# A change to a kernel

A Trainium2 kernel in Tile for eight cores. Each change is traced through the code before it is run; then its result is given, and at the end why.

## The inputs

From the reference program:

~~~python
kernel_name = 'mk_conv_seq_d2_conv_nchw512_f4ee38'
~~~

The reference program's inputs, by name, type and shape, before any split over the cores:

~~~text
x: bfloat16 [8, 512, 32, 32]
L0_conv_gn_weight: bfloat16 [512]
L0_conv_gn_bias: bfloat16 [512]
L0_conv_w_qkv: bfloat16 [1536, 512]
L0_conv_b_qkv: bfloat16 [1536]
L0_conv_w_proj: bfloat16 [512, 512]
L0_conv_b_proj: bfloat16 [512]
L1_conv_gamma: bfloat16 [512]
L1_conv_beta: bfloat16 [512]
L1_conv_q_w: bfloat16 [512, 512]
L1_conv_q_b: bfloat16 [512]
L1_conv_k_w: bfloat16 [512, 512]
L1_conv_k_b: bfloat16 [512]
L1_conv_v_w: bfloat16 [512, 512]
L1_conv_v_b: bfloat16 [512]
L1_conv_p_w: bfloat16 [512, 512]
L1_conv_p_b: bfloat16 [512]
~~~

## The kernel

This version passes the check below.

~~~python
from collections import deque
from contextlib import ExitStack
from concourse import bass, mybir
from concourse.libnrt import PhysicalAddress, logical_to_physical_core_id
from concourse.kernels.custom_comms.operand import get_peer_info
ET = mybir.EngineType
AF = mybir.ActivationFunctionType
OP = mybir.AluOpType
BF = mybir.dt.bfloat16
F32 = mybir.dt.float32
I32 = mybir.dt.int32
T = 1024
C = 512
LIM_LO = 2.0 ** -40
LIM_HI = 2.0 ** 40
def input_shard_spec():
    eight = ("core_a", "core_b", "hbm")
    return {"x": (eight, None, None, None), "L0_conv_w_proj": (eight, None), "L1_conv_k_w": (None, eight), "L1_conv_p_w": (eight, None)}
def make_identity(nc, t):
    nc.gpsimd.memset(t, 1.0)
    nc.gpsimd.affine_select(out=t, in_=t, pattern=[[-1, 128]], compare_op=OP.is_equal, fill=0.0, base=0, channel_multiplier=1)
def make_blocks(nc, t, size, value):
    n = 128 // size
    v = t.rearrange("p (g i) -> p g i", i=size)
    nc.gpsimd.memset(t, value)
    nc.gpsimd.affine_select(out=v, in_=v, pattern=[[-size, n], [0, size]], compare_op=OP.is_ge, fill=0.0, base=0, channel_multiplier=1)
    nc.gpsimd.affine_select(out=v, in_=v, pattern=[[size, n], [0, size]], compare_op=OP.is_ge, fill=0.0, base=size - 1, channel_multiplier=-1)
def kernel(tc, ins, outs):
    nc = tc.nc
    out = outs[0]
    ov = out.rearrange("b (ct p) h w -> p b ct (h w)", p=128)
    x_d = ins["x"].rearrange("b (ct p) h w -> p (b ct) (h w)", p=128)
    CH = 256
    NCH = T // CH
    with ExitStack() as es:
        const = es.enter_context(tc.tile_pool(name="const", bufs=1))
        work = es.enter_context(tc.tile_pool(name="work", bufs=1))
        pp = es.enter_context(tc.tile_pool(name="pp", bufs=4))
        pc = es.enter_context(tc.tile_pool(name="pc", bufs=2))
        small = es.enter_context(tc.tile_pool(name="small", bufs=4))
        psS = es.enter_context(tc.tile_pool(name="psS", bufs=3, space=bass.MemoryType.PSUM))
        psM = es.enter_context(tc.tile_pool(name="psM", bufs=2, space=bass.MemoryType.PSUM))
        es.enter_context(tc.manual_schedule(engines={ET.PE, ET.DVE, ET.Activation}))
        x = work.tile([128, 4, T], BF, name="x")
        for ct in range(4):
            (nc.sync if ct % 2 == 0 else nc.scalar).dma_start(out=x[:, ct], in_=x_d[:, ct])
        bq = ins["L0_conv_b_qkv"].rearrange("(hp h2 three j) -> three hp h2 j", h2=2, three=3, j=64)
        GW, GB, BQ, BP, GAM, BET, QB, VB2, PB, BV = range(10)
        names = {GW: "L0_conv_gn_weight", GB: "L0_conv_gn_bias", BP: "L0_conv_b_proj", GAM: "L1_conv_gamma", BET: "L1_conv_beta",
                 QB: "L1_conv_q_b", VB2: "L1_conv_v_b", PB: "L1_conv_p_b"}
        rows_a = const.tile([12, 128], BF, name="rows_a")
        rows_b = const.tile([28, 128], BF, name="rows_b")
        def load_vec(eng, i):
            dst = rows_a[4 * i:4 * i + 4, :] if i < 3 else rows_b[4 * i - 12:4 * i - 8, :]
            if i in names:
                eng.dma_start(out=dst, in_=ins[names[i]].rearrange("(a b) -> a b", b=128))
            else:
                eng.dma_start(out=dst.rearrange("a (h2 j) -> a h2 j", h2=2), in_=bq[0 if i == BQ else 2])
        load_vec(nc.sync, GW)
        load_vec(nc.sync, GB)
        load_vec(nc.sync, BQ)
        wr = work.tile([128, 4, C], BF, name="wr")
        nc.sync.dma_start(out=wr[:], in_=ins["L0_conv_w_qkv"].rearrange("(h x) c -> x h c", x=192)[0:128, 0:4])
        own = work.tile([128, C], BF, name="own")
        ownp = work.tile([64, C], BF, name="ownp")
        pid = nc.sync.partition_id()
        wown = ins["L0_conv_w_qkv"]
        nc.sync.dma_start(out=own[0:64], in_=wown[bass.ds(pid * 192 + 128, 64), :])
        nc.sync.dma_start(out=own[64:128], in_=wown[bass.ds((pid // 2) * 192 + (pid % 2) * 64 + 768, 64), :])
        nc.sync.dma_start(out=ownp[:], in_=ins["L0_conv_w_proj"][:, :])
        warm = const.tile([128, 512], BF, name="warm")
        nc.vector.memset(warm[:], 0.0)
        warmx = const.tile([128, 1], F32, name="warmx")
        nc.scalar.activation(warmx[:], warm[:, 0:1], AF.Exp)
        ident = const.tile([128, 128], BF, name="ident")
        make_identity(nc, ident[:])
        m16 = const.tile([128, 128], F32, name="m16")
        make_blocks(nc, m16[:], 16, 1.0 / 16)
        mhalf = const.tile([128, 4], F32, name="mhalf")
        nc.gpsimd.memset(mhalf[:], -0.5)
        m64 = const.tile([128, 128], F32, name="m64")
        make_blocks(nc, m64[:], 64, 1.0 / 64 / T)
        ones = const.tile([128, 128], BF, name="ones")
        nc.gpsimd.memset(ones[:], 1.0)
        mine = const.tile([128, 640], BF, name="mine")
        nc.gpsimd.memset(mine[:, 512:640], 0.0)
        vt = [work.tile([128, 8, 65], BF, name=f"vt{i}") for i in range(8)]
        for sb in range(8):
            nc.gpsimd.memset(vt[sb][:, :, 64:65], 1.0)
        def spin(n):
            ps = psS.tile([128, 512], F32, tag="S", name="spin")
            for i in range(n):
                nc.tensor.matmul(ps[:], lhsT=warm[:, 0:128], rhs=warm[:], start=True, stop=True)
        mine_a = work.tile([128, 4, 192], BF, name="mine_a", tag="r_L1_conv_q_w")
        every_a = work.tile([128, 8, 4 * 192], BF, name="every_a")
        ea = every_a[:].rearrange("p r (ct i) -> p r ct i", i=192)
        wT = [work.tile([128, 4, C], BF, name=f"wT{k}") for k in range(2)]
        wpT = work.tile([128, 4, C], BF, name="wpT")
        def flip_w(hp):
            ps = psS.tile([128, 2, 4, 128], BF, tag="S", name="tps")
            for e in range(2):
                for ct in range(4):
                    nc.tensor.transpose(ps[:, e, ct], wr[:, 2 * hp + e, ct * 128:(ct + 1) * 128], ident[:])
            def evac():
                for k in range(2):
                    nc.scalar.copy(wT[k][:, :, hp * 128:hp * 128 + 128].rearrange("p ct (e j) -> p e ct j", e=2), ps[:, :, :, 64 * k:64 * k + 64])
            return evac
        def flip_own():
            ps = psS.tile([128, 4, 192], BF, tag="S", name="ops")
            for ct in range(4):
                nc.tensor.transpose(ps[:, ct, 0:128], own[:, ct * 128:(ct + 1) * 128], ident[:])
                nc.tensor.transpose(ps[:, ct, 128:192], ownp[:, ct * 128:(ct + 1) * 128], ident[:64, :64])
            nc.scalar.copy(mine_a[:], ps[:])
        def gather_a():
            with tc.collective(replica_groups=[list(range(8))], shared_outs=[every_a[:]], sems=1) as cg:
                cg.remote_dma_broadcast_einops(every_a[:], mine_a[:].rearrange("p a b -> p (a b)"), remote_sem=cg.sems[0], repeat="R p f -> S p R f")
                cg.wait_inc(cg.sems[0], 16, acquire=[every_a[:]])
            for k in range(2):
                nc.gpsimd.tensor_copy(wT[k][:, :, 256:512].rearrange("p ct (h i) -> p ct h i", h=4),
                                      ea.rearrange("p (h k) ct i -> p k ct h i", k=2)[:, k, :, :, 64:128])
            nc.gpsimd.tensor_copy(wpT[:].rearrange("p ct (r i) -> p ct r i", r=8), ea[:, :, :, 128:192].rearrange("p r ct i -> p ct r i"))
        def affine(st, w, b):
            g = psM.tile([128, 4, 2], F32, tag="m", name="gps")
            gf = g[:].rearrange("p a b -> p (a b)")
            nc.tensor.matmul(gf, lhsT=m16[:], rhs=st[:].rearrange("p a b -> p (a b)"), start=True, stop=True)
            nc.tensor.transpose(vps[:], rows_a[:], ident[:12, :12])
            var = small.tile([128, 4], F32, name="var")
            gs = small.tile([128, 4, 2], F32, name="gs")
            nc.vector.tensor_copy(gs[:], g[:])
            nc.vector.tensor_tensor(var[:], gs[:, :, 0], gs[:, :, 0], OP.mult)
            nc.vector.tensor_tensor(var[:], gs[:, :, 1], var[:], OP.subtract)
            rs = small.tile([128, 4], F32, name="rs")
            nc.vector.tensor_scalar(var[:], in0=var[:], scalar1=0.0, scalar2=1e-5, op0=OP.max, op1=OP.add)
            nc.gpsimd.tensor_tensor(rs[:], var[:], mhalf[:, 0:4], OP.pow)
            late()
            flip_own()
            spin(4)
            nc.vector.tensor_copy(va[:].rearrange("p a b -> p (a b)"), vps[:])
            a = small.tile([128, 4], F32, name="a_g1")
            d = small.tile([128, 4], F32, name="d_g1")
            mw = small.tile([128, 4], F32, name="mw")
            nc.vector.tensor_tensor(mw[:], gs[:, :, 0], w, OP.mult)
            nc.vector.tensor_tensor(a[:], rs[:], w, OP.mult)
            nc.vector.tensor_tensor(d[:], rs[:], mw[:], OP.mult)
            nc.vector.tensor_tensor(d[:], b, d[:], OP.subtract)
            return a, d
        st1 = const.tile([128, 4, 2], F32, name="st1")
        junk = work.tile([128, T], BF, name="junk")
        va = const.tile([128, 3, 4], F32, name="va")
        vps = psM.tile([128, 12], BF, tag="m", name="vps")
        nc.scalar.activation(junk[:], x[:, 1], AF.Identity, scale=1.0 / T, accum_out=st1[:, 1, 0:1])
        nc.scalar.activation(junk[:], x[:, 1], AF.Square, scale=1.0 / 32, accum_out=st1[:, 1, 1:2])
        half3 = small.tile([128, 2], F32, name="half3")
        nc.scalar.activation(junk[:, 0:512], x[:, 3, 0:512], AF.Identity, scale=1.0 / T, accum_out=half3[:, 0:1])
        nc.scalar.activation(junk[:, 0:512], x[:, 3, 0:512], AF.Square, scale=1.0 / 32, accum_out=half3[:, 1:2])
        bs = {ct: small.tile([128, 2, 6], F32, name=f"bs{ct}") for ct in (0, 2, 3)}
        ag = {ct: small.tile([128, 2], F32, name=f"ag{ct}") for ct in (0, 2, 3)}
        m2 = small.tile([128, 1], F32, name="m2")
        def bn(ct, k):
            nc.vector.bn_stats(bs[ct][:, k], x[:, ct, k * 512:(k + 1) * 512])
        def agg(ct):
            nc.vector.bn_aggr(ag[ct][:], bs[ct][:].rearrange("p a b -> p (a b)"))
        def moments(ct):
            nc.vector.tensor_copy(st1[:, ct, 0:1], ag[ct][:, 0:1])
            nc.vector.scalar_tensor_tensor(st1[:, ct, 1:2], in0=ag[ct][:, 0:1], scalar=ag[ct][:, 0:1], in1=ag[ct][:, 1:2], op0=OP.mult, op1=OP.add)
        bn(0, 0)
        bn(0, 1)
        bn(2, 0)
        agg(0)
        bn(2, 1)
        moments(0)
        nc.vector.bn_stats(bs[3][:, 0], x[:, 3, 512:1024])
        agg(2)
        nc.vector.bn_aggr(ag[3][:], bs[3][:, 0])
        moments(2)
        nc.vector.scalar_tensor_tensor(m2[:], in0=ag[3][:, 0:1], scalar=ag[3][:, 0:1], in1=ag[3][:, 1:2], op0=OP.mult, op1=OP.add)
        nc.vector.scalar_tensor_tensor(st1[:, 3, 0:1], in0=ag[3][:, 0:1], scalar=0.5, in1=half3[:, 0:1], op0=OP.mult, op1=OP.add)
        nc.vector.scalar_tensor_tensor(st1[:, 3, 1:2], in0=m2[:], scalar=0.5, in1=half3[:, 1:2], op0=OP.mult, op1=OP.add)
        spin(12)
        flip_w(0)()
        late = flip_w(1)
        a1, d1 = affine(st1, va[:, GW], va[:, GB])
        gather_a()
        wks = work.tile([128, 4, 64], BF, name="wks")
        wps = work.tile([64, C], BF, name="wps")
        def load_w(name):
            t = work.tile([128, 4, C], BF, name="r_" + name)
            nc.sync.dma_start(out=t[:], in_=ins[name].rearrange("(ot p) c -> p ot c", p=128))
            return t
        for i in (BET, GAM, QB, VB2, BV, BP, PB):
            load_vec(nc.sync, i)
        w_qr = load_w("L1_conv_q_w")
        nc.sync.dma_start(out=wks[:], in_=ins["L1_conv_k_w"].rearrange("(ot p) c -> p ot c", p=128))
        nc.sync.dma_start(out=wps[:], in_=ins["L1_conv_p_w"][:, :])
        w_vr = load_w("L1_conv_v_w")
        h = work.tile([128, 4, T], BF, name="h")
        for th in range(2):
            cols = slice(th * 512, (th + 1) * 512)
            for ct in range(3):
                nc.vector.tensor_scalar(h[:, ct, cols], in0=x[:, ct, cols], scalar1=a1[:, ct:ct + 1], scalar2=d1[:, ct:ct + 1], op0=OP.mult, op1=OP.add)
            nc.scalar.activation(h[:, 3, cols], x[:, 3, cols], AF.Identity, scale=a1[:, 3:4], bias=d1[:, 3:4])
        q = [work.tile([128, T], BF, name=f"q{i}") for i in range(4)]
        k_ = [work.tile([128, T], BF, name=f"k{i}") for i in range(4)]
        aT = work.tile([128, 8, C], BF, name="aT")
        a_ = work.tile([128, 4, T], BF, name="a_")
        rall = const.tile([128, 72], F32, name="rall")
        rl0 = rall[:, 0:64].rearrange("p (a b) -> p a b", b=4)
        rl1 = rall[:, 64:72].rearrange("p (a b) -> p a b", b=2)
        def g_qk(hp, w, th):
            dst = (q if w == 0 else k_)[hp]
            ps = psM.tile([128, 512], F32, tag="m", name="qps")
            for ct in range(4):
                nc.tensor.matmul(ps[:], lhsT=wT[w][:, ct, hp * 128:(hp + 1) * 128], rhs=h[:, ct, th * 512:(th + 1) * 512], start=ct == 0, stop=ct == 3)
                if ct < 3:
                    yield
            if w == 1 and hp == 0:
                nc.scalar.copy(dst[:, th * 512:(th + 1) * 512], ps[:])
            elif w == 1:
                nc.vector.tensor_copy(dst[:, th * 512:(th + 1) * 512], ps[:])
            else:
                nc.vector.tensor_scalar(dst[:, th * 512:(th + 1) * 512], in0=ps[:], scalar1=va[:, BQ, hp:hp + 1], scalar2=None, op0=OP.add)
        def g_v(sb):
            ps = psM.tile([128, 512], F32, tag="m", name="vps2")
            for ct in range(4):
                nc.tensor.matmul(ps[:], lhsT=h[:, ct, sb * 128:(sb + 1) * 128], rhs=ea[:, :, ct, 0:64], start=ct == 0, stop=ct == 3)
                if ct < 3:
                    yield
            nc.vector.tensor_copy(vt[sb][:, :, 0:64], ps[:].rearrange("p (a b) -> p a b", b=64))
        def score(g):
            hp, th, sb = g // 16, g % 16 // 8, g % 8
            if g % 8 == 0:
                P[hp, th] = pp.tile([128, 2, 8, 512], BF, tag="P", name="P")
            S = psS.tile([128, 2, 512], F32, tag="S", name="S")
            for e in range(2):
                nc.tensor.matmul(S[:, e], lhsT=k_[hp][64 * e:64 * e + 64, sb * 128:(sb + 1) * 128],
                                 rhs=q[hp][64 * e:64 * e + 64, th * 512:(th + 1) * 512], start=True, stop=True)
            nc.scalar.activation(P[hp, th][:, :, sb], S[:], AF.Exp, scale=0.125)
        def g_av(hp, e, half):
            head = 2 * hp + e
            ps = psM.tile([128, 4, 65], F32, tag="m", name="avps")
            for i in range(4):
                for sb in range(8):
                    nc.tensor.matmul(ps[:, i], lhsT=P[hp, half][:, e, sb, i * 128:(i + 1) * 128], rhs=vt[sb][:, head], start=sb == 0, stop=sb == 7)
                if i < 3:
                    yield
            r = rl0[:, 2 * head + half]
            nc.vector.reciprocal(r, ps[:, :, 64])
            nc.vector.tensor_tensor(aT[:, half * 4:half * 4 + 4, head * 64:head * 64 + 64], ps[:, :, 0:64],
                                    r.unsqueeze(2).broadcast_to([128, 4, 64]), OP.mult)
        P = {}
        qk_half = lambda *a: list(g_qk(*a))
        v_proj = lambda *a: list(g_v(*a))
        attend = lambda *a: list(g_av(*a))
        def flip(hp, half, act=False):
            tp = psM.tile([128, 512], BF, tag="m", name="atp")
            for i in range(4):
                nc.tensor.transpose(tp[:, i * 128:(i + 1) * 128], aT[:, half * 4 + i, hp * 128:(hp + 1) * 128], ident[:])
            (nc.scalar.copy if act else nc.vector.tensor_copy)(a_[:, hp, half * 512:(half + 1) * 512], tp[:])
        every = work.tile([128, 8, 640], BF, name="every")
        M_t = work.tile([128, 4, C], BF, name="M", tag="wr")
        M = [M_t[:, 0:2], M_t[:, 2:4]]
        brow = const.tile([1, 2, C], BF, name="brow")
        vec = const.tile([128, 7, 4], F32, name="vec")
        vecb = const.tile([128, 7, 4], BF, name="vecb")
        raw = const.tile([128, 2, 4, 64], BF, name="raw")
        wpsT = const.tile([128, 4, 64], BF, name="wpsT")
        def vectors():
            ps = psM.tile([128, 28], BF, tag="m", name="vps2")
            nc.tensor.transpose(ps[:], rows_b[:], ident[:28, :28])
            nc.vector.tensor_copy(vec[:].rearrange("p a b -> p (a b)"), ps[:])
            nc.vector.tensor_copy(vecb[:].rearrange("p a b -> p (a b)"), ps[:])
        def col(i):
            return vec[:, i - 3]
        def colb(i, ct):
            return vecb[:, i - 3, ct:ct + 1]
        def flip_p():
            ps = psM.tile([128, 4, 64], BF, tag="m", name="pps")
            for mt in range(4):
                nc.tensor.transpose(ps[:, mt], wps[:, mt * 128:(mt + 1) * 128], ident[:64, :64])
            nc.vector.tensor_copy(wpsT[:], ps[:])
        def g_fold(i, l, r):
            ps = psM.tile([128, 4, 64], F32, tag="m", name="fps")
            for cb in range(4):
                for ot in range(4):
                    nc.tensor.matmul(ps[:, cb], lhsT=l[:, ot, cb * 128:(cb + 1) * 128], rhs=r[:, ot], start=ot == 0, stop=ot == 3)
                if cb % 2 == 0:
                    yield
            nc.vector.tensor_copy(raw[:, i], ps[:])
            nc.vector.tensor_tensor(mine[:, 256 * i:256 * i + 256].rearrange("p (a b) -> p a b", b=64), ps[:],
                                    col(GAM).unsqueeze(2).broadcast_to([128, 4, 64]), OP.mult)
        def fold_bias():
            ps = psM.tile([1, 2, 64], F32, tag="m", name="rps")
            for i, (b, w) in enumerate(((QB, wks), (VB2, wpsT))):
                for ct in range(4):
                    nc.tensor.matmul(ps[:, i], lhsT=colb(b, ct), rhs=w[:, ct], start=ct == 0, stop=False)
                for ct in range(4):
                    nc.tensor.matmul(ps[:, i], lhsT=colb(BET, ct), rhs=raw[:, i, ct], start=False, stop=ct == 3)
            nc.vector.tensor_copy(mine[0:1, 512:640], ps[:].rearrange("p a b -> p (a b)"))
        def gather():
            with tc.collective(replica_groups=[list(range(8))], shared_outs=[every[:]], sems=1) as cg:
                cg.remote_dma_broadcast_einops(every[:], mine[:], remote_sem=cg.sems[0], repeat="R p f -> S p R f")
                cg.wait_inc(cg.sems[0], 16, acquire=[every[:]])
        b0 = const.tile([128, 4], F32, name="b0")
        b1 = const.tile([128, 4], F32, name="b1")
        ub = const.tile([128, 4], F32, name="ub")
        def carried():
            ps = psM.tile([128, 4], F32, tag="m", name="bps")
            for ob in range(4):
                for ct in range(4):
                    nc.tensor.matmul(ps[:, ob:ob + 1], lhsT=wpT[:, ct, ob * 128:(ob + 1) * 128], rhs=colb(BV, ct), start=ct == 0, stop=ct == 3)
            nc.vector.tensor_tensor(b0[:], ps[:], col(BP), OP.add)
        def spread():
            for i in range(2):
                nc.gpsimd.tensor_copy(M[i][:].rearrange("p ct (r i) -> p r ct i", i=64), every[:, :, 128 * i:128 * i + 128].rearrange("p r (ct i) -> p r ct i", i=64))
            nc.gpsimd.tensor_copy(brow[:].rearrange("p b (r i) -> p r b i", i=64), every[0:1, :, 512:640].rearrange("p r (b i) -> p r b i", i=64))
        def gathered_bias():
            ps = psM.tile([128, 2, 4], F32, tag="m", name="gbps")
            for i in range(2):
                for cb in range(4):
                    nc.tensor.matmul(ps[:, i, cb:cb + 1], lhsT=brow[:, i, cb * 128:(cb + 1) * 128], rhs=ones[0:1, 0:1], start=True, stop=True)
            nc.vector.tensor_tensor(ub[:], ps[:, 0], col(GAM), OP.mult)
            nc.vector.tensor_tensor(b1[:], ps[:, 1], col(PB), OP.add)
        for w in range(2):
            qk_half(0, w, 0)
        qk_half(0, 1, 1)
        qk = lambda *a: ("b", lambda: g_qk(*a))
        vp = lambda sb: ("b", lambda: g_v(sb))
        av = lambda *a: ("b", lambda: g_av(*a))
        fl = lambda hp, half: ("s", lambda: flip(hp, half))
        def publish():
            fold_bias()
            gather()
            spread()
        order = deque([
            qk(0, 0, 1), vp(0), vp(1), vp(2), vp(3), vp(4), qk(1, 0, 0), qk(1, 1, 0), vp(5), qk(1, 1, 1), vp(6), vp(7), qk(1, 0, 1),
            av(0, 0, 0), av(0, 1, 0), qk(2, 0, 0), qk(2, 1, 0), av(0, 0, 1), fl(0, 0), av(0, 1, 1), qk(2, 1, 1),
            av(1, 0, 0), fl(0, 1), ("s", vectors), qk(2, 0, 1), av(1, 1, 0), av(1, 0, 1), fl(1, 0), qk(3, 0, 0), ("s", flip_p), qk(3, 1, 0), av(1, 1, 1), ("f", lambda: g_fold(0, w_qr, wks)), qk(3, 1, 1),
            av(2, 0, 0), fl(1, 1), qk(3, 0, 1), ("f", lambda: g_fold(1, w_vr, wpsT)), av(2, 1, 0), av(2, 0, 1), fl(2, 0), ("s", publish), av(2, 1, 1), fl(2, 1),
            av(3, 0, 0), av(3, 1, 0), ("s", carried)])
        smalls, folds, state = deque(), deque(), dict(now=None, done=0, fresh=True)
        def step():
            while state["now"] is None:
                if not order:
                    return False
                kind, f = order.popleft()
                if kind == "s":
                    smalls.append(f)
                elif kind == "f":
                    folds.append(f)
                else:
                    state.update(now=f(), done=0)
            if next(state["now"], 0) is None:
                state["done"] += 1
            else:
                state.update(now=None, fresh=False)
            return True
        quota, spent = 0.0, 0
        total = sum({"b": 4, "f": 2, "s": 0}[kind] for kind, _ in order)
        for g0 in range(0, 64, 3):
            for g in range(g0, min(g0 + 3, 64)):
                score(g)
                quota += 70 / 30 if g < 30 else (total - 70) / 34
            state["fresh"] = True
            if folds and (state["now"] is None or state["done"] <= 1):
                list(folds.popleft()())
                spent += 2
            while spent < quota and step():
                spent += 1
                if smalls and state["now"] is not None and state["fresh"] and state["done"] <= 1:
                    smalls.popleft()()
            if smalls and (state["now"] is None or state["done"] == 3):
                smalls.popleft()()
        while step() or smalls or folds:
            while folds:
                list(folds.popleft()())
            while smalls:
                smalls.popleft()()
        x1 = work.tile([128, 4, T], BF, name="x1")
        xb = work.tile([128, 4, T], BF, name="xb", tag="x")
        h2 = work.tile([128, 4, T], BF, name="h2", tag="h")
        u = work.tile([128, 4, T], BF, name="u", tag="aT")
        sAB = const.tile([128, 4, 2, 2], F32, name="sAB")
        pr = {}
        added = {(1, 1), (2, 1), (3, 1)}
        def proj(ob, th, cts, addx=False):
            if (ob, th) not in pr:
                if (ob, th) == (1, 1):
                    pr[ob, th] = psM.tile([128, 512], F32, tag="m", name="pps")[:]
                elif th:
                    pr[ob, th] = psS.tile([128, 512], F32, tag="S", name="pps")[:]
                else:
                    both = psS.tile([128, 2, 512], F32, tag="S", name="pps")
                    pr[ob, th], pr[ob + 1, th] = both[:, 0], both[:, 1]
            cols = slice(th * 512, (th + 1) * 512)
            if addx:
                nc.tensor.matmul(pr[ob, th], lhsT=ident[:], rhs=x[:, ob, cols], start=True, stop=False)
            for ct in cts:
                nc.tensor.matmul(pr[ob, th], lhsT=wpT[:, ct, ob * 128:(ob + 1) * 128], rhs=a_[:, ct, cols], start=ct == 0 and (ob, th) not in added, stop=ct == 3)
        def finish0(ob, th, mode=0):
            cols = slice(th * 512, (th + 1) * 512)
            sa, sb = sAB[:, ob, th, 0:1], sAB[:, ob, th, 1:2]
            if mode == 2:
                nc.scalar.activation(x1[:, ob, cols], pr[ob, th], AF.Identity, bias=b0[:, ob:ob + 1], accum_out=sa)
                nc.scalar.activation(junk[:, cols], pr[ob, th], AF.Square, bias=b0[:, ob:ob + 1], accum_out=sb)
                return
            nc.vector.scalar_tensor_tensor(x1[:, ob, cols], in0=pr[ob, th], scalar=b0[:, ob:ob + 1], in1=x[:, ob, cols], op0=OP.add, op1=OP.add, accum_out=sa)
            if mode == 1:
                nc.vector.scalar_tensor_tensor(junk[:, 0:512], in0=x1[:, ob, cols], scalar=1.0, in1=x1[:, ob, cols], op0=OP.mult, op1=OP.mult, accum_out=sb)
            else:
                nc.scalar.activation(junk[:, cols], x1[:, ob, cols], AF.Square, accum_out=sb)
        rs2 = {}
        def stats2(o):
            g = psM.tile([128, 2, 2, 2], F32, tag="m", name="gps2")
            nc.tensor.matmul(g[:].rearrange("p a b c -> p (a b c)"), lhsT=m64[:], rhs=sAB[:, o:o + 2].rearrange("p a b c -> p (a b c)"), start=True, stop=True)
            gs = small.tile([128, 2, 2], F32, name="gs2")
            nc.vector.tensor_reduce(gs[:], g[:].rearrange("p a b c -> p a c b"), axis=mybir.AxisListType.X, op=OP.add)
            var = small.tile([128, 2], F32, name="var2")
            nc.vector.tensor_tensor(var[:], gs[:, :, 0], gs[:, :, 0], OP.mult)
            nc.vector.tensor_tensor(var[:], gs[:, :, 1], var[:], OP.subtract)
            rs = small.tile([128, 2], F32, name="rs2")
            nc.vector.tensor_scalar(var[:], in0=var[:], scalar1=0.0, scalar2=1e-5, op0=OP.max, op1=OP.add)
            nc.gpsimd.tensor_tensor(rs[:], var[:], mhalf[:, 0:2], OP.pow)
            for i in range(2):
                rs2[o + i] = gs[:, i, 0:1], rs[:, i:i + 1]
        def apply2(ob):
            m, rs = rs2[ob]
            for th in range(2):
                cols = slice(th * 512, (th + 1) * 512)
                nc.vector.tensor_scalar(h2[:, ob, cols], in0=x1[:, ob, cols], scalar1=m, scalar2=rs, op0=OP.subtract, op1=OP.mult)
        for ob in range(2):
            proj(ob, 0, (0, 1, 2))
        flip(3, 0)
        attend(3, 0, 1)
        proj(0, 0, (3,))
        proj(1, 0, (3,))
        finish0(0, 0)
        finish0(1, 0)
        attend(3, 1, 1)
        proj(2, 0, (0, 1, 2, 3))
        proj(3, 0, (0, 1, 2, 3))
        flip(3, 1, act=True)
        finish0(2, 0)
        finish0(3, 0)
        proj(0, 1, (0, 1, 2))
        proj(1, 1, (0,), addx=True)
        proj(0, 1, (3,))
        proj(1, 1, (1, 2, 3))
        finish0(0, 1, 1)
        finish0(1, 1, 2)
        proj(2, 1, (0, 1, 2, 3), addx=True)
        stats2(0)
        finish0(2, 1, 2)
        proj(3, 1, (0, 1, 2, 3), addx=True)
        finish0(3, 1, 2)
        gathered_bias()
        spin(2)
        apply2(0)
        apply2(1)
        ut = {}
        def u_part(cb, th, cts):
            if (cb, th) not in ut:
                if cb < 3:
                    if (cb, 0) not in ut:
                        both = psS.tile([128, T], F32, tag="S", name="ups")
                        ut[cb, 0], ut[cb, 1] = both[:, 0:512], both[:, 512:1024]
                else:
                    ut[cb, th] = psM.tile([128, 512], F32, tag="m", name="ups2")[:]
            for ct in cts:
                nc.tensor.matmul(ut[cb, th], lhsT=M[ct // 2][:, ct % 2, cb * 128:(cb + 1) * 128], rhs=h2[:, ct, th * 512:(th + 1) * 512], start=ct == 0, stop=ct == 3)
        def u_all(cbs, cts):
            for cb in cbs:
                for th in range(2):
                    u_part(cb, th, cts)
        def u_out(cb, th, eng):
            cols = slice(th * 512, (th + 1) * 512)
            if eng == 0:
                nc.scalar.activation(u[:, cb, cols], ut[cb, th], AF.Identity, bias=ub[:, cb:cb + 1], scale=col(GAM)[:, cb:cb + 1])
            else:
                nc.vector.tensor_scalar(u[:, cb, cols], in0=ut[cb, th], scalar1=col(GAM)[:, cb:cb + 1], scalar2=ub[:, cb:cb + 1], op0=OP.mult, op1=OP.add)
        u_all((0, 1, 2), (0,))
        stats2(2)
        u_all((0, 1, 2), (1,))
        apply2(2)
        u_all((3,), (0, 1))
        apply2(3)
        u_all((0, 1, 2, 3), (2,))
        for cb in (3, 0, 1, 2):
            for th in range(2):
                u_part(cb, th, (3,))
            for th in range(2):
                u_out(cb, th, th)
        vn = [work.tile([128, C], BF, name=f"vn{i}", tag=f"vt{i}") for i in range(8)]
        def vn_proj(sb):
            ps = psM.tile([128, 512], F32, tag="m", name="nps")
            for ct in range(4):
                nc.tensor.matmul(ps[:], lhsT=h2[:, ct, sb * 128:(sb + 1) * 128], rhs=every[:, :, 256 + ct * 64:320 + ct * 64], start=ct == 0, stop=ct == 3)
            if sb % 2:
                nc.vector.tensor_copy(vn[sb][:], ps[:])
            else:
                nc.scalar.copy(vn[sb][:], ps[:])
        scale2 = float(C) ** -0.5
        grp = T // CH
        def scores1(ci, Pc, sg):
            S = psS.tile([128, grp, CH], F32, tag="S", name="S1")
            for i in range(grp):
                sb = sg * grp + i
                for ct in range(4):
                    nc.tensor.matmul(S[:, i], lhsT=h2[:, ct, sb * 128:(sb + 1) * 128], rhs=u[:, ct, ci * CH:(ci + 1) * CH], start=ct == 0, stop=ct == 3)
            nc.scalar.activation(Pc[:, sg * grp:(sg + 1) * grp], S[:], AF.Exp, scale=scale2)
        recv = [pp.tile([128, 8, 4, CH], BF, tag="P", name="recv") for _ in range(NCH)]
        flag = const.tile([1, 8], I32, name="flag")
        flags = const.tile([1, 8, 8], I32, name="flags")
        nc.gpsimd.memset(flag[:], 0)
        ccs = ExitStack()
        cc = ccs.enter_context(tc.collective(replica_groups=[list(range(8))], shared_outs=[r[:] for r in recv] + [flags[:]], sems=2 * NCH + 4))
        ys = [work.tile([128, 4, CH], BF, name=f"y{ci}", tag=f"q{ci}") for ci in range(NCH)]
        def send(ci):
            cols = slice(ci * CH, (ci + 1) * CH)
            rv = recv[ci]
            y = ys[ci]
            last = ci + 1 == NCH
            groups = [(ob, ob + 1) for ob in range(4)] if last else [(0, 2), (2, 3), (3, 4)] if ci + 2 == NCH else [(0, 2), (2, 4)]
            s0 = 2 * ci + last
            for arm in tc.SwitchCoreId([ET.Pool, ET.SP], n=128):
                rank = arm.logical % 8
                PA = lambda l: PhysicalAddress.from_phys(logical_to_physical_core_id(l, arm.node_id_4), node_id=arm.node_id_4)
                dst = PA(arm.logical - rank)
                if rank:
                    p = get_peer_info(arm.pa, dst)
                    for i, (o0, o1) in enumerate(groups):
                        cc.remote_dma(rv[:, rank, o0:o1], y[:, o0:o1], remote_sem=cc.sems[s0 + i], pid=p.peer_pid, routing_id=p.peer_routing_id, dma_engine_mask=p.peer_dma_mask)
                else:
                    if ci == 0:
                        cc.wait_entry_barrier(synchronizes=[])
                    tot = sum(get_peer_info(PA(arm.logical + j), dst).peer_dma_mask.bit_count() for j in range(1, 8))
                    for i, (o0, o1) in enumerate(groups):
                        for a, b in ([[(0, 1), (1, 2), (2, 3)], [], [(3, 4)], []][i] if last else [(o0, o1)]):
                            nc.sync.dma_start(out=ov[:, 0, a:b, cols], in_=y[:, a:b])
                        cc.wait_inc(cc.sems[s0 + i], tot, acquire=[rv[:, :, o0:o1]])
                        for ob in range(o0, o1):
                            nc.sync.dma_start(out=ov[:, 1:8, ob, cols], in_=rv[:, 1:8, ob])
        part = {}
        def presum(ci):
            part[ci] = small.tile([128, CH], BF, name="part", bufs=2)
            with nc.allow_low_precision(reason="four terms, summed in fp32 by the engine, rounded once like the bf16 terms themselves"):
                nc.vector.tensor_reduce(part[ci][:], Pc[ci][:, 0:grp].rearrange("p s t -> p t s"), axis=mybir.AxisListType.X, op=OP.add)
        def rowsum1(ci):
            lp = psS.tile([128, 2], F32, tag="S", name="lps")
            first = grp - 1 if ci in part else 0
            for i in range(2):
                t = slice(i * 128, (i + 1) * 128)
                for sb in range(first, 8):
                    nc.tensor.matmul(lp[:, i:i + 1], lhsT=part[ci][:, t] if ci in part and sb < grp else Pc[ci][:, sb, t], rhs=ones[:, 0:1], start=sb == first, stop=sb == 7)
            r = rl1[:, ci]
            nc.vector.reciprocal(r, lp[:])
            dg = small.tile([128, 2, 128], BF, name="dg", bufs=2)
            for i in range(2):
                nc.vector.tensor_scalar(dg[:, i], in0=ident[:], scalar1=r[:, i:i + 1], scalar2=None, op0=OP.mult)
            return dg
        def spread1(dg):
            ps = psS.tile([128, CH], F32, tag="S", name="rbps")
            nc.tensor.matmul(ps[:], lhsT=ones[:], rhs=dg[:].rearrange("p a b -> p (a b)"), start=True, stop=True)
            rl = small.tile([128, CH], F32, name="rl", bufs=2)
            nc.scalar.copy(rl[:], ps[:])
            return rl
        def raise_flag():
            hi = small.tile([128, 1], F32, name="hi")
            nc.vector.tensor_reduce(hi[:], rall[:], axis=mybir.AxisListType.X, op=OP.max)
            lo = small.tile([128, 1], F32, name="lo")
            nc.vector.tensor_reduce(lo[:], rall[:], axis=mybir.AxisListType.X, op=OP.min)
            ok = small.tile([128, 1], F32, name="ok")
            nc.vector.tensor_scalar(ok[:], in0=lo[:], scalar1=LIM_LO, scalar2=None, op0=OP.is_ge)
            nc.vector.scalar_tensor_tensor(ok[:], in0=hi[:], scalar=LIM_HI, in1=ok[:], op0=OP.is_le, op1=OP.mult)
            bad = small.tile([128, 1], BF, name="bad")
            nc.vector.tensor_scalar(bad[:], in0=ok[:], scalar1=-1.0, scalar2=1.0, op0=OP.mult, op1=OP.add)
            return bad
        def send_flag(bad):
            ps = psS.tile([1, 1], F32, tag="S", name="badps")
            nc.tensor.matmul(ps[:], lhsT=bad[:], rhs=ones[:, 0:1], start=True, stop=True)
            nc.vector.tensor_copy(flag[:, 0:1], ps[:])
        def attend1(ci, Pc, rl, ob, mid=None):
            ps = psM.tile([128, CH], F32, tag="m", name="ops")
            for sb in range(8):
                nc.tensor.matmul(ps[:], lhsT=vn[sb][:, ob * 128:(ob + 1) * 128], rhs=Pc[:, sb], start=sb == 0, stop=sb == 7)
            if mid is not None:
                rl = spread1(mid)
            tmp = small.tile([128, CH], BF, name="tmp")
            nc.vector.tensor_tensor(tmp[:], ps[:], rl[:], OP.mult)
            nc.vector.tensor_tensor(ys[ci][:, ob], tmp[:], xb[:, ob, ci * CH:(ci + 1) * CH], OP.add)
            return rl
        Pc = [pc.tile([128, 8, CH], BF, tag="Pc", name="Pc")]
        for sb in range(4):
            vn_proj(sb)
        scores1(0, Pc[0], 0)
        scores1(0, Pc[0], 1)
        vn_proj(4)
        vn_proj(5)
        dg = rowsum1(0)
        vn_proj(6)
        vn_proj(7)
        rl = spread1(dg)
        for ob in range(4):
            nc.vector.tensor_scalar(xb[:, ob], in0=x1[:, ob], scalar1=b1[:, ob:ob + 1], scalar2=None, op0=OP.add)
        for ci in range(NCH):
            left = NCH - 1 - ci
            if left:
                Pc.append(pc.tile([128, 8, CH], BF, tag="Pc", name="Pc"))
            rl = attend1(ci, Pc[ci], rl, 0, None if left else dg)
            if left > 1:
                scores1(ci + 1, Pc[ci + 1], 0)
            attend1(ci, Pc[ci], rl, 1)
            if left > 1:
                presum(ci + 1)
            if left > 1:
                scores1(ci + 1, Pc[ci + 1], 1)
            elif left:
                scores1(ci + 1, Pc[ci + 1], 0)
            else:
                send_flag(bad)
            attend1(ci, Pc[ci], rl, 2)
            if left > 1:
                dg = rowsum1(ci + 1)
            elif left:
                presum(ci + 1)
                scores1(ci + 1, Pc[ci + 1], 1)
            attend1(ci, Pc[ci], rl, 3)
            if left > 1:
                rl = spread1(dg)
            elif left:
                dg = rowsum1(ci + 1)
                bad = raise_flag()
            send(ci)
        cc.remote_dma_broadcast_einops(flags[:], flag[:], remote_sem=cc.sems[2 * NCH + 3], repeat="R p f -> S p R f")
        cc.wait_inc(cc.sems[2 * NCH + 3], 16, acquire=[flags[:]])
        ccs.close()
        anybad = const.tile([1, 1], I32, name="anybad")
        nc.vector.tensor_reduce(anybad[:], flags[:].rearrange("p a b -> p (a b)"), axis=mybir.AxisListType.X, op=OP.max)
        def softmax_rows(S, scale):
            Sf = S[:].rearrange("p a b -> p (a b)")
            nm = small.tile([128, 1], F32, name="nm")
            nc.vector.tensor_reduce(nm[:], Sf, axis=mybir.AxisListType.X, op=OP.max)
            nc.vector.tensor_scalar(nm[:], in0=nm[:], scalar1=-scale, scalar2=None, op0=OP.mult)
            Pn = pc.tile([128, 8, 128], BF, tag="Pc", name="Pn")
            l = small.tile([128, 1], F32, name="lrow")
            nc.scalar.activation(Pn[:].rearrange("p a b -> p (a b)"), Sf, AF.Exp, scale=scale, bias=nm[:], accum_out=l[:])
            nc.vector.reciprocal(l[:], l[:])
            nc.vector.tensor_scalar(Pn[:], in0=Pn[:], scalar1=l[:], scalar2=None, op0=OP.mult)
            tp = psM.tile([128, 8, 128], BF, tag="m", name="ptp")
            for sb in range(8):
                nc.tensor.transpose(tp[:, sb], Pn[:, sb], ident[:])
            PT = pc.tile([128, 8, 128], BF, tag="Pc", name="PT")
            nc.vector.tensor_copy(PT[:], tp[:])
            return PT
        v = nc.values_load(anybad[0:1, 0:1], min_val=0, max_val=128)
        with tc.If(v > 0):
            x = work.tile([128, 4, T], BF, name="x", tag="x")
            h = work.tile([128, 4, T], BF, name="h", tag="h")
            for ct in range(4):
                nc.sync.dma_start(out=x[:, ct], in_=x_d[:, ct])
                nc.vector.tensor_scalar(h[:, ct], in0=x[:, ct], scalar1=a1[:, ct:ct + 1], scalar2=d1[:, ct:ct + 1], op0=OP.mult, op1=OP.add)
            q = [work.tile([128, T], BF, name=f"q{i}", tag=f"q{i}") for i in range(4)]
            k_ = [work.tile([128, T], BF, name=f"k{i}", tag=f"k{i}") for i in range(4)]
            vt = [work.tile([128, 8, 65], BF, name=f"vt{i}", tag=f"vt{i}") for i in range(8)]
            aT = work.tile([128, 8, C], BF, name="aT", tag="aT")
            for hp in range(4):
                for w in range(2):
                    for th in range(2):
                        qk_half(hp, w, th)
            for sb in range(8):
                v_proj(sb)
            for hp in range(4):
                for tb in range(8):
                    for e in range(2):
                        S = psS.tile([128, 2, 512], F32, tag="S", name="Sf")
                        for th in range(2):
                            nc.tensor.matmul(S[:, th], lhsT=q[hp][64 * e:64 * e + 64, tb * 128:(tb + 1) * 128],
                                             rhs=k_[hp][64 * e:64 * e + 64, th * 512:(th + 1) * 512], start=True, stop=True)
                        PT = softmax_rows(S, 0.125)
                        ps = psM.tile([128, 64], F32, tag="m", name="afps")
                        head = 2 * hp + e
                        for sb in range(8):
                            nc.tensor.matmul(ps[:], lhsT=PT[:, sb], rhs=vt[sb][:, head, 0:64], start=sb == 0, stop=sb == 7)
                        nc.vector.tensor_copy(aT[:, tb, head * 64:head * 64 + 64], ps[:])
                for half in range(2):
                    flip(hp, half)
            pr.clear()
            added.clear()
            for th in range(2):
                for ob in range(4):
                    proj(ob, th, (0, 1, 2, 3))
                    finish0(ob, th)
            h2 = work.tile([128, 4, T], BF, name="h2", tag="h")
            u = work.tile([128, 4, T], BF, name="u", tag="aT")
            xb = work.tile([128, 4, T], BF, name="xb", tag="x")
            vn = [work.tile([128, C], BF, name=f"vn{i}", tag=f"vt{i}") for i in range(8)]
            for o in (0, 2):
                stats2(o)
                for ob in (o, o + 1):
                    apply2(ob)
                    nc.vector.tensor_scalar(xb[:, ob], in0=x1[:, ob], scalar1=b1[:, ob:ob + 1], scalar2=None, op0=OP.add)
            ut.clear()
            for cb in range(4):
                for th in range(2):
                    u_part(cb, th, (0, 1, 2, 3))
                for th in range(2):
                    u_out(cb, th, th)
            for sb in range(8):
                vn_proj(sb)
            yf = [work.tile([128, 2, 4, 256], BF, name=f"yf{half}", tag=("r_L1_conv_q_w", "r_L1_conv_v_w")[half]) for half in range(2)]
            for tb in range(8):
                S = psS.tile([128, 2, 512], F32, tag="S", name="Sf")
                for th in range(2):
                    for ct in range(4):
                        nc.tensor.matmul(S[:, th], lhsT=u[:, ct, tb * 128:(tb + 1) * 128], rhs=h2[:, ct, th * 512:(th + 1) * 512], start=ct == 0, stop=ct == 3)
                PT = softmax_rows(S, scale2)
                for ob in range(4):
                    ps = psM.tile([128, 128], F32, tag="m", name="ofps")
                    for sb in range(8):
                        nc.tensor.matmul(ps[:], lhsT=vn[sb][:, ob * 128:(ob + 1) * 128], rhs=PT[:, sb], start=sb == 0, stop=sb == 7)
                    nc.vector.tensor_tensor(yf[tb // 4][:, tb % 4 // 2, ob, tb % 2 * 128:tb % 2 * 128 + 128], ps[:], xb[:, ob, tb * 128:(tb + 1) * 128], OP.add)
            rf = [pp.tile([128, 8, 4, 256], BF, tag="P", name="rf") for _ in range(4)]
            with tc.collective(replica_groups=[list(range(8))], shared_outs=[r[:] for r in rf], sems=4) as cf:
                for i in range(4):
                    cf.remote_dma_broadcast_einops(rf[i][:].rearrange("p r a b -> p r (a b)"), yf[i // 2][:, i % 2].rearrange("p a b -> p (a b)"),
                                                   remote_sem=cf.sems[i], repeat="R p f -> S p R f")
                for i in range(4):
                    cf.wait_inc(cf.sems[i], 16, acquire=[rf[i][:]])
            for i in range(4):
                for ob in range(4):
                    nc.sync.dma_start(out=ov[:, :, ob, i * 256:(i + 1) * 256], in_=rf[i][:, :, ob])
~~~

## The check

Each version is built for the chip and then run in the instruction-level simulator with its race detector on. The run must end, and the outputs must be finite and agree with the reference within bounds. A version can fail by a data race, a semaphore race, a deadlock, NaN or inf, wrong values, a read of memory that it has not written, or a refusal by the build. The simulator fills memory that was never written with NaN and refuses most reads of bytes that still belong to an earlier tile. Tile gives a tile its slot at its first write; tiles of one tag take their slots in the order in which the code first writes them, while other ready work may be reordered; a deadlock over slots is found when the kernel is built.

## Change 1, to the kernel above

~~~diff
--- before.py
+++ after.py
@@ -361,14 +361,17 @@
                 score(g)
                 quota += 70 / 30 if g < 30 else (total - 70) / 34
             state["fresh"] = True
+            quiet = False
             if folds and (state["now"] is None or state["done"] <= 1):
                 list(folds.popleft()())
                 spent += 2
+                state["fresh"] = False
+                quiet = True
             while spent < quota and step():
                 spent += 1
                 if smalls and state["now"] is not None and state["fresh"] and state["done"] <= 1:
                     smalls.popleft()()
-            if smalls and (state["now"] is None or state["done"] == 3):
+            if smalls and not quiet and (state["now"] is None or state["done"] == 3):
                 smalls.popleft()()
         while step() or smalls or folds:
             while folds:
~~~

### Trace

1. Hunk, first part: `quiet = False` is set for each group of three scores. After `list(folds.popleft()())`, `state["fresh"] = False` and `quiet = True` are added. Hunk, second part: the end-of-group pop of `smalls` also needs `not quiet`. No tile, bank, semaphore or tag is edited. What changes is the traced order of flips, `vectors`, `flip_p`, `publish` and `carried` relative to the folds. PE, DVE and Activation are under `manual_schedule`, so code order is their order.

2. Who depends on whom among these items? `g_fold` reads `col(GAM)`, which `vectors` writes in `vec`. The second fold is `g_fold(1, w_vr, wpsT)`, and `wpsT` is written only by `flip_p`, in `nc.vector.tensor_copy(wpsT[:], ps[:])`. `fold_bias` reads `raw` and `wpsT`. `smalls` and `folds` are separate deques, so nothing but the timing of the pops orders `flip_p` against the second fold.

3. Counting: `order` has 35 "b" items of 4 steps and 2 folds of 2, so `total` = 144. Quota rises by 7 per group up to group 10 (70), then by 3 * 74/34 = 6.529. Quotas of groups 11 to 19 are 76.53, 83.06, 89.59, 96.12, 102.65, 109.18, 115.71, 122.24 and 128.76. `spent` stops at the ceiling of each. Rounding near 70 cannot alter these ceilings.

4. First trips, groups 1 to 10: no small or fold has been reached. After step 70, item 18, `av(0, 0, 1)`, stands at done 2. Nothing differs from before.

5. Groups 11 to 13. Step 73 queues `fl(0, 0)`, with fresh already False. Group 12 ends at step 84 with now None and pops it. Step 85 queues `fl(0, 1)` and `vectors`. Fresh is True and done is 1, so `fl(0, 1)` runs. Group 13 ends at step 90, done 2, leaving [vectors].

6. Groups 14 to 15. Steps 91 to 97 queue `fl(1, 0)` and end at done 1. Steps 98 to 103 queue `flip_p` at step 101 and end at item 26 with done 3, so `vectors` runs. Could the first fold come before `vec` is written? It is queued only at step 109, so that suspicion closes. `smalls` = [fl(1,0), flip_p].

7. Group 16 covers steps 104 to 110. Step 109 queues the first fold, and the group ends on item 28 at done 2, so nothing is popped. Group 17 opens at done 2, so the fold test fails. Steps 111 to 116 end with item 29 finished and now None, `quiet` is False, and `fl(1, 0)` runs. `smalls` = [flip_p].

8. Group 18, first trip through the changed lines. Now is None, so the first fold runs and `spent` = 118. It reads `w_qr`, `wks` and `vec`, all written. Fresh becomes False and `quiet` True. Five steps remain up to 123. The first (b-step 117) queues `fl(1, 1)` and starts `qk(3, 0, 1)` at done 1. Previously fresh was True here and `flip_p` was popped. Now `state["fresh"]` is False and it is not. B-steps 118 to 120 finish item 30. B-step 121 queues the second fold and starts `av(2, 1, 0)` at done 1. The tail pop is barred by `not quiet` and would also fail on done 1. `smalls` = [flip_p, fl(1,1)] and `folds` = [fold 1].

9. Group 19. After three scores the test is `if folds and (state["now"] is None or state["done"] <= 1)`. Done is 1, so `g_fold(1, w_vr, wpsT)` is traced at once. Its matmuls use `rhs=r[:, ot]`, which is `wpsT[:, ot]`. Has any earlier line written `wpsT`? It is a `const` tile with no memset, no DMA and no other writer. `flip_p` still sits in `smalls`. The read precedes every write.

10. Can reordering rescue it? The dependency tracker takes code order. A write traced later becomes a write after the read, and PE's order is manual. The matmul therefore reads bytes that nothing has filled. If those bytes were let through, NaN would travel into `raw`, `mine` and the gathered `M` and `vn` operands, but the read comes first.

11. Remaining places. The second fold sets `quiet` again, delaying `flip_p` further. `publish` stands behind `flip_p` in the FIFO and fold 1 has already been traced, so its own inputs are written, though from bad data. PSUM tag "m" keeps its two slots; each small allocates, uses and evacuates one tile within its call, so no slot cycle appears.

12. Weighing: the one fault is the second fold's read of `wpsT` before `flip_p`. It is fixed by build-time counting and so occurs on every schedule. The forecast is a refused read of never-written memory, with NaN as the alternative reporting.

Verdict before the run: it reads memory that it has not written, or goes out of bounds (chance of passing: 3 in 100).

### Result

The version read memory that it had not written, or went out of bounds.

~~~text
concourse.bass_interp.WorkerFailure: Worker process crashed during simulation: 1 (exit code 1), 2 (exit code 1), 3 (exit code 1), 4 (exit code 1), 5 (exit code 1), 6 (exit code 1), 7 (exit code 1), 8 (exit code 1)
Worker 1 raised RuntimeError: Attempt to read data for sbuf tensor wpsT_327 (id: 72) accessed memory that's uninitialized
(The other workers' errors are in this exception's `raised`, and on stderr.)
~~~

## Trying a fix

Steps 8 and 9 found this fault: workers 1 to 8 crash, and worker 1 names `wpsT_327` (id 72) as uninitialized, the operand of the second fold. A repair must order `flip_p` before it; queueing `flip_p` beside `vectors` does so and keeps `quiet` and the cleared `fresh`.

~~~diff
--- before.py
+++ after.py
@@ -335,5 +335,5 @@
             qk(0, 0, 1), vp(0), vp(1), vp(2), vp(3), vp(4), qk(1, 0, 0), qk(1, 1, 0), vp(5), qk(1, 1, 1), vp(6), vp(7), qk(1, 0, 1),
             av(0, 0, 0), av(0, 1, 0), qk(2, 0, 0), qk(2, 1, 0), av(0, 0, 1), fl(0, 0), av(0, 1, 1), qk(2, 1, 1),
-            av(1, 0, 0), fl(0, 1), ("s", vectors), qk(2, 0, 1), av(1, 1, 0), av(1, 0, 1), fl(1, 0), qk(3, 0, 0), ("s", flip_p), qk(3, 1, 0), av(1, 1, 1), ("f", lambda: g_fold(0, w_qr, wks)), qk(3, 1, 1),
+            av(1, 0, 0), fl(0, 1), ("s", vectors), ("s", flip_p), qk(2, 0, 1), av(1, 1, 0), av(1, 0, 1), fl(1, 0), qk(3, 0, 0), qk(3, 1, 0), av(1, 1, 1), ("f", lambda: g_fold(0, w_qr, wks)), qk(3, 1, 1),
             av(2, 0, 0), fl(1, 1), qk(3, 0, 1), ("f", lambda: g_fold(1, w_vr, wpsT)), av(2, 1, 0), av(2, 0, 1), fl(2, 0), ("s", publish), av(2, 1, 1), fl(2, 1),
             av(3, 0, 0), av(3, 1, 0), ("s", carried)])
~~~

`vectors` still runs at the end of group 15; `flip_p` now runs at the end of group 17, before the folds of groups 18 and 19. `fl(1, 0)` slips to group 20 and `publish` to the final drain, after both folds and before `gathered_bias`. Big-item counts and the release of `P` stay the same, and each small still opens one "m" tile. The remaining risk is a fault in the late gather hidden by the first crash; it looks small. Chance of passing: 93 in 100.

The patched version passed the check.

The run confirms that the printed order no longer reads `wpsT` before `flip_p`; the patched version was not run on a chip. The patch cures the fault and keeps both flags. It gives up an early `fl(1, 0)`, by the recount moved from group 17 to 20. The deques remain unlinked, so another item list or quota could reopen it; the fold's own test is the other place to mend.

## Why change 1 failed

The deciding rule is that dependencies are recorded in code order: a reader traced before the only writer gets no dependency on it. Before the change, `fresh` was still True on the first step after the first fold, so `flip_p` was popped there, one group before the second fold. Nothing else linked the two deques. A chip would be harmed: the matmuls would use leftover bytes instead of the transposed weights, spoiling `mine[:, 256:512]` (not run).

The trace in hindsight. Steps 8 and 9 decided it, and the recount agrees with their counts. Step 1 is too wide: by the recount `flip_p` is the only small item whose place relative to a fold changes. Step 10 is false in "NaN would travel into `raw`, `mine` and the gathered `M`": `spread` fills `M` from columns 0 to 255 of `every`, which come from the first fold, while the second fills 256 to 511, read by `vn_proj`. Step 11 is false in "The second fold sets `quiet` again, delaying `flip_p` further": in group 19 the first step after the fold reaches done 2, a later step starts item 32 with `fresh` already False, and the group ends at done 1, so `flip_p` would not have been popped there without the new flags either. The result settles the alternative in step 12: the uninitialized read is reported rather than NaN. The pass of the patched version shows no second fault behind it in the simulator. No step rested on left-out lines.

To carry over. When a change alters when deferred work is popped from separate queues, replay the counters up to each consumer and confirm that the item writing its operand, here `flip_p` for `wpsT`, has already been popped.
